# A change to a kernel

A Trainium2 kernel in raw Bass. Each change is traced through the code before it is run; then its result is given, and at the end why.

## The inputs

From the reference program:

~~~python
kernel_name = 'mk_lm_tower_d1_tok_ids768_r4_7f8bb7'
~~~

The reference program's inputs, by name, type and shape:

~~~text
x: int32 [4, 1024]
L0_tok_W: float32 [8000, 192]
L0_attn_ln_w: float32 [192]
L0_attn_ln_b: float32 [192]
L0_attn_in_proj_w: float32 [768, 192]
L0_attn_conv_w: float32 [384, 1, 4]
L0_attn_conv_b: float32 [384]
L0_attn_x_proj_w: float32 [80, 384]
L0_attn_dt_proj_w: float32 [384, 48]
L0_attn_dt_proj_b: float32 [384]
L0_attn_A_log: float32 [384, 16]
L0_attn_D_param: float32 [384]
L0_attn_out_proj_w: float32 [192, 384]
L0_ffn_ln_gamma: float32 [192]
L0_ffn_ln_beta: float32 [192]
L0_ffn_router_w: float32 [192, 8]
L0_ffn_w1: float32 [8, 192, 768]
L0_ffn_w2: float32 [8, 768, 192]
~~~

## The kernel

This version passes the check below. Parts that the changes do not touch are left out, as marked.

~~~python
from contextlib import ExitStack
import numpy as np
import concourse.bass as bass
from concourse import mybir
F32 = mybir.dt.float32
BF16 = mybir.dt.bfloat16
U32 = mybir.dt.uint32
I32 = mybir.dt.int32
ALU = mybir.AluOpType
ACT = mybir.ActivationFunctionType
AX_X = mybir.AxisListType.X
P = 128
VOCAB = 8000
D = 192
DH = D - P
DI = 384
MT = DI // P
N = 16
TAPS = 4
R = 48
BATCH, SEQ = 4, 1024
TOK = BATCH * SEQ
CH = 512
TPC = CH // P
HALVES = SEQ // CH
NCH = TOK // CH
GT = TOK // P
DFF, E = 768, 8
FT = DFF // P
EPS = 1e-5
DT0, B0, C0, XR = 0, 64, 96, 112
CG = 2
ROW_ID, ROW_W, ROW_E, ROW = D, D + 1, D + 3, D + 5
TS = 256
TT = TS // P
LIST = TOK + TS
PAD_ROW = E * LIST
NT = 40
assert (2 * TOK + E * (TS - 1)) // TS < NT and NT % 4 == 0
HALO = TAPS - 1
HS = 4
AHEAD = 3
PAST = 0x7FFFFFFF
EXP_LN = "natural_log_exp_and_others"
ORDER = ["pre CONV2", "post OUT0", "post OUT1", "pre RES0", "pre XP", "pre RES1", "pre DT0", "pre DT1",
         "post TA", "post TB", "pre DT2", "pre RES2", "post LOGITS", "early TA", "early TB", "early IN0",
         "early IN1", "early IN2", "post RANKS", "early CONV0", "early CONV1"]
USES = len(ORDER)
EARLY = [x[6:] for x in ORDER if x.startswith("early ")]
PRE = [x[4:] for x in ORDER if x.startswith("pre ")]
POST = [x[5:] for x in ORDER if x.startswith("post ")]
assert len(ORDER) == len(EARLY) + len(PRE) + len(POST)
EMPTY = ("RANKS",)
FIRST_USE = len(POST) - len(EMPTY)
FIRST_SCAN = 2 * len(EARLY) + len(PRE)
def bank_of(b, i):
    return i % 2, b * USES + i // 2
# ... lines 58 to 71 left out
def post_use(b, r, what):
    if isinstance(b, int) and 2 * b + r >= NCH - 2:
        return bank_of(0, FIRST_SCAN + (NCH - 1) * USES + (2 * b + r - NCH + 2) * len(POST) + POST.index(what))
    return bank_of(b, FIRST_SCAN + (r + 1) * USES + ORDER.index("post " + what))
def settle(eng, passed):
    eng.sem_inc(passed, 1)
def mamba_moe(nc, ids, emb, c128, ident_d, sel_d, before_d, w_in, w_x, w_dt, w_out, router_w, w1, w2,
              out, c_scratch, lists):
    with ExitStack() as ctx:
        def sb(name, shape, dt=F32, stack=ctx):
            return stack.enter_context(nc.sbuf_tensor(name, shape, dt))
        def ps(name, shape, stack=ctx):
            return stack.enter_context(nc.psum_tensor(name, shape, F32))
        def sem(name):
            return ctx.enter_context(nc.semaphore(name))
# ... lines 87 to 91 left out
            def __init__(self, name):
                self.stats = sb(f"{name}_stats", [P, TPC, 6])
                self.mv = sb(f"{name}_mv", [P, TPC, 2])
                self.var_eps = sb(f"{name}_var_eps", [P, TPC])
                self.rstd = sb(f"{name}_rstd", [P, TPC])
                self.stats_done = sem(f"{name}_stats_done")
                self.aggr_done = sem(f"{name}_aggr_done")
                self.var_ready = sem(f"{name}_var_ready")
                self.rstd_done = sem(f"{name}_rstd_done")
                self.norm_done = sem(f"{name}_norm_done")
# ... lines 102 to 114 left out
        passed = sem("passed")
# ... lines 116 to 123 left out
        def cols(width):
            nonlocal at
            v = vec[:, at:at + MT * width].rearrange("p (m k) -> p m k", m=MT)
            at += MT * width
            return v
        conv_w, conv_b, dt_b, d_par, a_log = cols(TAPS), cols(1), cols(1), cols(1), cols(N)
        def layer_norm_stats(dve, w, src, k):
            for i in range(TPC):
                last = nc.vector.bn_stats(w.stats[:, i, :], src[i])
            last.then_inc(w.stats_done, 1)
            dve.wait_ge(w.stats_done, k + 1)
            settle(dve, passed)
            for i in range(TPC):
                last = nc.vector.bn_aggr(w.mv[:, i, :], w.stats[:, i, :])
            last.then_inc(w.aggr_done, 1)
            dve.wait_ge(w.aggr_done, k + 1)
            nc.vector.tensor_scalar(w.var_eps[:, :], w.mv[:, :, 1], EPS, None, ALU.add).then_inc(w.var_ready, 1)
        def layer_norm_power(pool, w, k):
            pool.wait_ge(w.var_ready, k + 1)
            nc.gpsimd.tensor_tensor(w.rstd[:, :], w.var_eps[:, :], minus_half[:, :], ALU.pow)\
                .then_inc(w.rstd_done, 1)
        def layer_norm_apply(dve, w, src, dst, k):
            dve.wait_ge(w.rstd_done, k + 1)
            for i in range(TPC):
                last = nc.vector.tensor_scalar(dst[i], src[i], w.mv[:, i, 0:1], w.rstd[:, i:i + 1],
                                               ALU.subtract, ALU.mult)
            last.then_inc(w.norm_done, 1)
            dve.wait_ge(w.norm_done, k + 1)
        with ExitStack() as mctx:
# ... lines 153 to 181 left out
            before = sb("before", [P, P], F32, mctx)
# ... lines 183 to 257 left out
            def no(b, r):
                return b * 2 + r
            @block.sync
            def _(sp):
                sp.dma_start(ids_sb[:, :], ids).then_inc(ids_in, 16)
                for dst, src in ((vec[:, :], c128), (ident[:, :], ident_d), (sel[:, :, :], sel_d),
                                 (w_in_a[:, :], w_in[0:P, :]), (w_in_b[:, :], w_in[P:D, :]),
                                 (w_x_sb[:, :, :], w_x.rearrange("(m p) r -> p m r", p=P)),
                                 (w_dt_sb[:, :], w_dt), (before[:, :], before_d),
                                 (router_a[:, :], router_w[0:P, :]), (router_b[:, :], router_w[P:D, :]),
                                 (w_out_sb[:, :, :], w_out.rearrange("(m p) r -> p m r", p=P))):
                    sp.dma_start(dst, src).then_inc(weights_in, 16)
                def spread_c(b, r, first=False):
                    c, s = no(b, r), r % 2
                    sp.wait_ge(rows_ready, 2 * c + 2)
                    sp.dma_start(c_scratch[s], c_rows[:, :]).then_inc(c_stored, 16)
                    sp.wait_ge(c_stored, 16 * c + 16)
                    settle(sp, passed)
                    for g in range(N // CG):
                        if not (first and g < 2):
                            sp.wait_ge(hc_ready, c * N + (g - 1) * CG + 2)
                            settle(sp, passed)
                        src = c_scratch[s:s + 1, g * CG:(g + 1) * CG, :].broadcast_to([P, CG, CH])
                        sp.dma_start(c_bc[:, g % 2, :, :], src).then_inc(c_loaded[g % 2], 16)
                def store_residual(b, r):
                    c = no(b, r)
                    sp.wait_ge(residual_added, c + 1)
                    settle(sp, passed)
                    src = h_all[:, bass.ds(c * TPC, TPC), :]
                    sp.dma_start(out[bass.ds(c * CH, CH), :].rearrange("(g p) d -> p g d", p=P), src)\
                        .then_inc(stored, 16)
                spread_c(0, 0, first=True)
                with sp.Fori(0, BATCH - 1) as b:
                    spread_c(b, 1)
                    store_residual(b, 0)
                    spread_c(b, 2)
                    store_residual(b, 1)
                spread_c(BATCH - 1, 1)
                store_residual(BATCH - 1, 0)
                store_residual(BATCH - 1, 1)
                sp.wait_ge(stored, 16 * NCH)
                sp.wait_ge(pad_ready, 1)
                sp.dma_start(lists[PAD_ROW:PAD_ROW + TS, :].rearrange("(i p) d -> p i d", p=P), pad[:, :, :])\
                    .then_inc(padded, 16)
                sp.wait_ge(table_ready, 1)
                for e in range(E):
                    end = sp.value_load(count_i[0:1, e:e + 1], min_val=e * LIST, max_val=e * LIST + TOK)
                    sp.dma_start(lists[bass.ds(end, TS), :].rearrange("(i p) d -> p i d", p=P), pad[:, :, :])\
                        .then_inc(padded, 16)
                sp.wait_ge(padded, 16 * (E + 1))
            @block.gpsimd
            def _(pool):
# ... lines 310 to 322 left out
                for g in range(GT):
                    if g in (0, TPC):
                        pool.wait_ge(h_zero, 1 if g == 0 else 2)
                    if g == 2 * TPC:
                        pool.wait_ge(half_ready, 1)
                    if g >= 2 * TPC and g % 2 == 0 and (g - 2 * TPC) // 2 < 4:
                        layer_norm_power(pool, pre_norm, (g - 2 * TPC) // 2)
                    nc.gpsimd.indirect_dma_start(
                        h_all[:, g, :], None, emb, bass.IndirectOffsetOnAxis(ids_sb[:, g:g + 1].bitcast(U32), 0),
                        bounds_check=VOCAB - 1, oob_is_err=False).then_inc(gathered[min(g // TPC, 2)], 16)
                def scatter(b, r, k):
                    s, choice, i = r % 2, k // TPC, k % TPC
                    nc.gpsimd.indirect_dma_start(
                        lists, bass.IndirectOffsetOnAxis(slot[:, s, choice, i:i + 1], 0), row[:, s, i, :], None,
                        bounds_check=E * LIST - 1, oob_is_err=False).then_inc(scattered[s], 16)
                def scan_chunk(b, r, first=False, last=False):
                    c, s = no(b, r), r % 2
                    for n in range(N):
# ... lines 341 to 378 left out
            def _(act):
# ... lines 380 to 385 left out
                def evacuate(b, r, u, dst, r0=0, r1=P, **kw):
                    k, uses = pre_use(b, r, u)
                    act.wait_ge(filled[k], uses + 1)
                    func = ACT.Identity if kw else ACT.Copy
                    nc.scalar.activation(dst, work[k][r0:r1, :], func, **kw).then_inc(freed[k], 1)
                def post_norm_out(b, r):
                    for what, dst, r1, part in (("TA", xm_a, P, 0), ("TB", xm_b, DH, 1)):
                        k, uses = post_use(b, r, what)
                        act.wait_ge(filled[k], uses + 1)
                        nc.scalar.activation(dst[:, :], work[k][0:r1, :], ACT.Identity,
                                             scale=gamma[part], bias=beta[part]).then_inc(freed[k], 1)
                def router_exp(b, r):
                    act.wait_ge(soft_step, 2 * no(b, r) + 2)
                    nc.scalar.activation(prob[:, 1, :, :], prob[:, 0, :, :], ACT.Exp).then_inc(prob_exp, 1)
                def norm_out(b, r, part):
                    dst, rows = ((xn_a, P), (xn_b, DH))[part]
                    evacuate(b, r, ("TA", "TB")[part], dst[:, :], 0, rows, scale=ln_w[part], bias=ln_b[part])
                def xin_out(b, r, m):
                    if m == 0:
                        act.wait_ge(halo_ready, no(b, r) + 1)
                    evacuate(b, r, f"IN{m}", xin[:, m, HALO:HALO + CH])
                def gres_out(b, r, m):
                    evacuate(b, r, f"RES{m}", gres[:, r % 2, m, :])
                def conv_out(b, r, m):
                    evacuate(b, r, f"CONV{m}", u_sb[:, r % 2, m, :], bias=conv_b[:, m, :])
                def silus(b, r, gate_chunk):
                    k, uses = pre_use(b, r, "CONV2")
                    act.wait_ge(freed[k], uses + 2)
                    nc.scalar.activation(u_sb[:, r % 2, :, :], u_sb[:, r % 2, :, :], ACT.Silu).then_inc(silu_done, 1)
                    if gate_chunk:
                        nc.scalar.activation(gres[:, 1 - r % 2, :, :], gres[:, 1 - r % 2, :, :], ACT.Silu)\
                            .then_inc(silu_done, 1)
                    nc.scalar.preload_act_table_set(EXP_LN)
                def rows_out(b, r):
                    c = no(b, r)
                    k, uses = pre_use(b, r, "XP")
                    act.wait_ge(filled[k], uses + 1)
                    nc.scalar.activation(b_rows[:, :], work[k][B0:B0 + N, :], ACT.Copy).then_inc(rows_ready, 1)
                    if not (isinstance(c, int) and c == 0):
                        act.wait_ge(c_stored, 16 * c)
                    nc.scalar.activation(c_rows[:, :], work[k][C0:C0 + N, :], ACT.Copy).then_inc(rows_ready, 1)
                    evacuate(b, r, "XP", dt_sb[:, :], DT0, DT0 + R)
                def dt_out(b, r, m):
                    evacuate(b, r, f"DT{m}", delta[:, r % 2, m, :], bias=dt_b[:, m, :])
                def softplus_abs(b, r):
                    c, s = no(b, r), r % 2
                    for m in range(MT):
                        k, uses = pre_use(b, r, f"DT{m}")
                        act.wait_ge(freed[k], uses + 2)
                    nc.scalar.activation(du[:, s, :, :], delta[:, s, :, :], ACT.Abs).then_inc(abs_done, 1)
                def softplus_exp(b, r):
                    c, s = no(b, r), r % 2
                    act.wait_ge(abs_done, c + 1)
                    nc.scalar.activation(du[:, s, :, :], du[:, s, :, :], ACT.Exp, scale=-1.0).then_inc(exp_done, 1)
                    act.wait_ge(exp_done, c + 1)
                    nc.scalar.activation(sp_one[:, :, :], du[:, s, :, :], ACT.Copy, bias=1.0).then_inc(one_done, 1)
                def softplus_ln(b, r):
                    act.wait_ge(sp_step, 2 * no(b, r) + 1)
                    nc.scalar.activation(sp_one[:, :, :], sp_one[:, :, :], ACT.Ln).then_inc(ln_done, 1)
                def scan_chunk(b, r, first=False, last=False):
                    c, s = no(b, r), r % 2
                    act.wait_ge(delta_ready, c + 1)
# ... lines 448 to 521 left out
            def _(pe):
                pe.wait_ge(weights_in, 16 * 11)
                pe.wait_ge(diag_ready, 1)
                def claim(use):
                    k, uses = use
                    pe.wait_ge(freed[k], uses + 1)
                    return k
                def moved(b, r, u):
                    k, uses = pre_use(b, r, u)
                    pe.wait_ge(freed[k], uses + 2)
                def turn(b, r, part):
                    pe.wait_ge(pre_norm.norm_done, 2 * no(b, r) + 2)
                    u, c0, rows = (("TA", 0, P), ("TB", P, DH))[part]
                    k = claim(pre_use(b, r, u))
                    settle(pe, passed)
                    for i in range(TPC):
                        mm = nc.tensor.transpose(work[k][0:rows, i * P:(i + 1) * P],
                                                 x1[:, i, c0:c0 + rows], ident[:, :])
                    mm.then_inc(filled[k], 1)
                def project_in(b, r, u, m):
                    if u == "IN0":
                        moved(b, r, "TA")
                        moved(b, r, "TB")
                    k = claim(pre_use(b, r, u))
                    nc.tensor.matmul(work[k][:, :], w_in_a[:, m * P:(m + 1) * P], xn_a[:, :], start=True, stop=False)
                    nc.tensor.matmul(work[k][:, :], w_in_b[:, m * P:(m + 1) * P], xn_b[:, :], start=False, stop=True)\
                        .then_inc(filled[k], 1)
                def convolve(b, r, m):
                    moved(b, r, f"IN{m}")
                    k = claim(pre_use(b, r, f"CONV{m}"))
                    for tap in range(TAPS):
                        mm = nc.tensor.matmul(work[k][:, :], conv_diag[:, m, tap, :], xin[:, m, tap:tap + CH],
                                              start=(tap == 0), stop=(tap == TAPS - 1))
                    mm.then_inc(filled[k], 1)
                def project_x(b, r):
                    c = no(b, r)
                    pe.wait_ge(silu_done, 2 * c + 1)
                    k = claim(pre_use(b, r, "XP"))
                    for m in range(MT):
                        mm = nc.tensor.matmul(work[k][0:XR, :], w_x_sb[:, m, :], u_sb[:, r % 2, m, :],
                                              start=(m == 0), stop=(m == MT - 1))
                    mm.then_inc(filled[k], 1)
                def project_dt(b, r, m):
                    moved(b, r, "XP")
                    k = claim(pre_use(b, r, f"DT{m}"))
                    nc.tensor.matmul(work[k][:, :], w_dt_sb[:, m * P:(m + 1) * P], dt_sb[:, :],
                                     start=True, stop=True).then_inc(filled[k], 1)
                def post_turn(b, r):
                    pe.wait_ge(post_norm.norm_done, 2 * no(b, r) + 2)
                    for what, c0, rows in (("TA", 0, P), ("TB", P, DH)):
                        k = claim(post_use(b, r, what))
                        settle(pe, passed)
                        for i in range(TPC):
                            mm = nc.tensor.transpose(work[k][0:rows, i * P:(i + 1) * P],
                                                     row[:, r % 2, i, c0:c0 + rows], ident[:, :])
                        mm.then_inc(filled[k], 1)
                def route(b, r):
                    for what in ("TA", "TB"):
                        k, uses = post_use(b, r, what)
                        pe.wait_ge(freed[k], uses + 2)
                    k = claim(post_use(b, r, "LOGITS"))
                    for i in range(TPC):
                        for part, (xm, rt) in enumerate(((xm_a, router_a), (xm_b, router_b))):
                            mm = nc.tensor.matmul(work[k][:, i * E:(i + 1) * E], xm[:, i * P:(i + 1) * P], rt[:, :],
                                                  start=(part == 0), stop=(part == 1))
                    mm.then_inc(filled[k], 1)
                def rank(b, r):
                    pe.wait_ge(picked, no(b, r) + 1)
                    k = claim(post_use(b, r, "RANKS"))
                    both = pick[:, 2, :, :].rearrange("p i e -> p (i e)")
                    nc.tensor.matmul(work[k][:, 0:TPC * E], before[:, :], both, start=True, stop=True)
                    nc.tensor.matmul(work[k][:, TPC * E:2 * TPC * E], ones[:, :], both, start=True, stop=True)\
                        .then_inc(filled[k], 1)
                def project_out(b, r, pair):
                    pe.wait_ge(gated, no(b, r) + 1)
                    k = claim(post_use(b, r, f"OUT{pair}"))
                    for i in range(2):
                        t = (2 * pair + i) * P
                        for m in range(MT):
                            mm = nc.tensor.matmul(work[k][:, i * D:(i + 1) * D], yg[:, m, t:t + P],
                                                  w_out_sb[:, m, :], start=(m == 0), stop=(m == MT - 1))
                    mm.then_inc(filled[k], 1)
                def broadcast_b(b, r, n):
                    if n >= N:
                        r, n = r + 1, n - N
                    c = no(b, r)
                    if n == 0:
                        pe.wait_ge(parts_ready, c + 1)
                    pe.wait_ge(dbu_ready, c * N + n + 1)
                    nc.tensor.matmul(b_bc[:, :], sel[:, n, :], b_parts[:, r % 2, :], start=True, stop=True)\
                        .then_inc(b_bc_ready, 1)
                def skip(b, r):
                    c = no(b, r)
                    if not (isinstance(c, int) and c == 0):
                        pe.wait_ge(gated, c)
                    for m in range(MT):
                        nc.tensor.matmul(y_ps[:, m, :], d_diag[:, m, :], u_sb[:, r % 2, m, :], start=True, stop=False)
                def scan_chunk(b, r, first=False, last=False):
                    c = no(b, r)
                    if first:
                        for n in range(AHEAD):
                            broadcast_b(b, r, n)
                    for n in range(N):
# ... lines 625 to 628 left out
                        for m in range(MT):
                            mm = nc.tensor.matmul(y_ps[:, m, :], ident[:, :], hc[:, n % HS, m, :],
                                                  start=False, stop=(n == N - 1))
                        mm.then_inc(hc_added, 1)
                        if n > 0 and not (last and n + AHEAD >= N):
                            broadcast_b(b, r, n + AHEAD)
# ... lines 635 to 703 left out
            def _(dve):
# ... lines 705 to 731 left out
                def norm_source(b, r):
                    return [h_all[:, bass.ds((no(b, r)) * TPC + i, 1), :].rearrange("p a d -> p (a d)")
                            if not isinstance(b, int) else h_all[:, no(b, r) * TPC + i, :] for i in range(TPC)]
                def norm_stats(b, r, step):
                    layer_norm_stats(dve, pre_norm, norm_source(b, r) if step == 0 else x1_tiles, 2 * no(b, r) + step)
                def norm_apply(b, r, step):
                    if step == 0 and not (isinstance(b, int) and no(b, r) == 0):
                        pb, pr = (b, r - 1)
                        k, uses = pre_use(pb, pr, "TB")
                        dve.wait_ge(filled[k], uses + 1)
                    layer_norm_apply(dve, pre_norm, norm_source(b, r) if step == 0 else x1_tiles, x1_tiles,
                                     2 * no(b, r) + step)
                def next_halo(b, r):
                    k, uses = pre_use(b, r - 1, "CONV2")
                    dve.wait_ge(filled[k], uses + 1)
                    settle(dve, passed)
                    if r % 2:
                        nc.vector.tensor_copy(xin[:, :, 0:HALO], xin[:, :, CH:CH + HALO]).then_inc(halo_ready, 1)
                    else:
                        nc.vector.memset(xin[:, :, 0:HALO], 0.0).then_inc(halo_ready, 1)
# ... lines 752 to 767 left out
                def softplus_mid(b, r):
                    c, s = no(b, r), r % 2
                    dve.wait_ge(one_done, c + 1)
                    nc.vector.scalar_tensor_tensor(du[:, s, :, :], sp_one[:, :, :], 1.0, du[:, s, :, :],
                                                   ALU.subtract, ALU.subtract).then_inc(sp_step, 1)
                    dve.wait_ge(sp_step, 2 * c + 1)
                    nc.vector.scalar_tensor_tensor(delta[:, s, :, :], delta[:, s, :, :], 0.0, du[:, s, :, :],
                                                   ALU.max, ALU.subtract).then_inc(sp_step, 1)
                def softplus_end(b, r):
                    c, s = no(b, r), r % 2
                    dve.wait_ge(ln_done, c + 1)
                    dve.wait_ge(sp_step, 2 * c + 2)
                    nc.vector.tensor_tensor(delta[:, s, :, :], delta[:, s, :, :], sp_one[:, :, :], ALU.add)\
                        .then_inc(delta_ready, 1)
                    dve.wait_ge(delta_ready, c + 1)
                    dve.wait_ge(silu_done, 2 * c + 1)
                    nc.vector.tensor_tensor(du[:, s, :, :], delta[:, s, :, :], u_sb[:, s, :, :], ALU.mult)\
                        .then_inc(du_ready, 1)
                def post_norm_source(b, r):
                    if isinstance(b, int):
                        return [h_all[:, no(b, r) * TPC + i, :] for i in range(TPC)]
                    return [h_all[:, bass.ds(no(b, r) * TPC + i, 1), :].rearrange("p a d -> p (a d)")
                            for i in range(TPC)]
                def post_norm_first(b, r):
                    for pair in range(TPC // 2):
                        k, uses = post_use(b, r, f"OUT{pair}")
                        dve.wait_ge(freed[k], uses + 2)
                    settle(dve, passed)
                    layer_norm_stats(dve, post_norm, post_norm_source(b, r), 2 * no(b, r))
                def post_norm_mid(b, r):
                    c = no(b, r)
                    x3_tiles = [x3[:, i, :] for i in range(TPC)]
                    layer_norm_apply(dve, post_norm, post_norm_source(b, r), x3_tiles, 2 * c)
                    h = h_all[:, bass.ds(c * TPC, TPC), :]
                    nc.vector.tensor_tensor(h, h, x3[:, :, :], ALU.add).then_inc(residual_added, 1)
                    layer_norm_stats(dve, post_norm, x3_tiles, 2 * c + 1)
                def post_norm_last(b, r):
                    c, s = no(b, r), r % 2
                    if not (isinstance(c, int) and c == 0):
                        dve.wait_ge(scattered[s], 16 * 2 * TPC * (b + (r + 1) // 2))
                    layer_norm_apply(dve, post_norm, [x3[:, i, :] for i in range(TPC)],
                                     [row[:, s, i, 0:D] for i in range(TPC)], 2 * c + 1)
                def router_max(b, r):
                    c = no(b, r)
                    k, uses = post_use(b, r, "LOGITS")
                    dve.wait_ge(filled[k], uses + 1)
                    logits = work[k][:, 0:TPC * E].rearrange("p (i e) -> p i e", e=E)
                    nc.vector.tensor_reduce(col[:, 0, :], logits, AX_X, ALU.max).then_inc(soft_step, 1)
                    dve.wait_ge(soft_step, 2 * c + 1)
                    nc.vector.tensor_tensor(prob[:, 0, :, :], logits,
                                            col[:, 0, :].unsqueeze(2).broadcast_to([P, TPC, E]),
                                            ALU.subtract).then_inc(soft_step, 1)
                    dve.wait_ge(soft_step, 2 * c + 2)
                    settle(dve, freed[k])
                def choose(b, r):
                    c, s = no(b, r), r % 2
# ... lines 824 to 832 left out
                    dve.wait_ge(t, 8 * c + 3)
                    settle(dve, passed)
                    for i in range(TPC):
                        last = nc.vector.max(top[:, i, :], prob[:, 2, i, :])
                    last.then_inc(t, 1)
                    dve.wait_ge(t, 8 * c + 4)
                    settle(dve, passed)
                    for i in range(TPC):
                        last = nc.vector.max_index(top_i[:, i, :], top[:, i, :], prob[:, 2, i, :])
# ... lines 842 to 860 left out
                def find_slots(b, r):
# ... lines 862 to 874 left out
                    dve.wait_ge(rank_step, 6 * c + 5)
                    settle(dve, freed[k])
                    nc.vector.tensor_tensor(placed[:, :, :, :], pick[:, 0:2, :, :],
                                            place[:, :, :].unsqueeze(1).broadcast_to([P, 2, TPC, E]), ALU.mult)\
# ... lines 879 to 883 left out
                def gate(b, r):
                    c = no(b, r)
                    dve.wait_ge(hc_added, (c + 1) * N + HS)
                    dve.wait_ge(silu_done, 2 * c + (2 if isinstance(c, int) and c == NCH - 1 else 3))
                    nc.vector.tensor_tensor(yg[:, :, :], y_ps[:, :, :], gres[:, r % 2, :, :], ALU.mult)\
                        .then_inc(gated, 1)
                def add_out(b, r, pair):
                    k, uses = post_use(b, r, f"OUT{pair}")
                    dve.wait_ge(filled[k], uses + 1)
                    h = h_all[:, bass.ds(no(b, r) * TPC + 2 * pair, 2), :]
                    nc.vector.tensor_tensor(h, h, work[k][:, 0:2 * D].rearrange("p (a d) -> p a d", a=2),
                                            ALU.add).then_inc(freed[k], 1)
                def scan_chunk(b, r, first=False, last=False):
                    c, s = no(b, r), r % 2
                    dve.wait_ge(du_ready, c + 1)
                    if s == 1:
                        dve.wait_ge(last_saved, (b + 1) * N + 2)
                    for n in range(N):
                        q = c * N + n
                        dve.wait_ge(b_bc_ready, q + 1)
                        if not (first and n == 0):
                            dve.wait_ge(scanned, q * MT)
                        nc.vector.tensor_tensor(
# ... lines 907 to 913 left out
                        for m in range(MT):
                            dve.wait_ge(decay_ready, q * MT + m + 1)
                            init = 0.0 if s == 0 else h_last[:, m, n:n + 1]
                            nc.vector.tensor_tensor_scan(hst[:, n % 2, m, :], decay[m],
                                                         dbu[:, n % 2, m, :], init, ALU.mult, ALU.add)\
                                .then_inc(scanned, 1)
                        if not first and n == 1:
                            gate(b, r - 1)
                        if not first:
                            if n in (4, 5):
                                add_out(b, r - 1, n - 4)
# ... lines 925 to 932 left out
                            if n == 13:
                                choose(b, r - 1)
                        if not last:
                            if n == 3:
                                norm_stats(b, r + 2, 0)
# ... lines 938 to 945 left out
                            if n == 13:
                                softplus_mid(b, r + 1)
                    if not last:
                        softplus_end(b, r + 1)
                    if not first:
                        find_slots(b, r - 1)
                for k in range(2):
# ... lines 953 to 962 left out
                dve.wait_ge(gathered[2], 16 * (GT - 2 * TPC))
                scan_chunk(0, 0, first=True)
                with dve.Fori(0, BATCH - 1) as b:
                    scan_chunk(b, 1)
                    scan_chunk(b, 2)
                scan_chunk(BATCH - 1, 1, last=True)
                gate(BATCH - 1, 1)
                for pair in range(TPC // 2):
# ... lines 971 to 978 left out
                def step(instruction):
                    steps[0] += 1
                    instruction.then_inc(table_step, 1)
                    dve.wait_ge(table_step, steps[0])
# ... lines 983 to 992 left out
                step(nc.vector.scalar_tensor_tensor(
                    fit[:, :, :], tile_no[:, :].unsqueeze(2).broadcast_to([P, NT, E]), 1.0 / TS,
                    tile_end[:, :].unsqueeze(1).broadcast_to([P, NT, E]), ALU.mult, ALU.is_ge))
                step(nc.vector.tensor_reduce(te_f[:, :], fit[:, :, :], AX_X, ALU.add))
                step(nc.vector.tensor_scalar(te_i[:, :], te_f[:, :], float(E - 1), None, ALU.min))
                step(nc.vector.tensor_tensor(fit[:, :, :], te_f[:, :].unsqueeze(2).broadcast_to([P, NT, E]),
                                             expert_no[:, :].unsqueeze(1).broadcast_to([P, NT, E]), ALU.is_equal))
                step(nc.vector.tensor_tensor(fit[:, :, :], fit[:, :, :],
                                             tiles_of[:, :].unsqueeze(1).broadcast_to([P, NT, E]), ALU.mult))
                step(nc.vector.tensor_reduce(row_f[:, :], fit[:, :, :], AX_X, ALU.add))
                step(nc.vector.tensor_scalar(idle[:, :], te_f[:, :], float(E), None, ALU.is_lt))
                step(nc.vector.tensor_tensor(idle[:, :], idle[:, :], tile_no[:, :], ALU.mult))
                step(nc.vector.tensor_tensor(row_f[:, :], row_f[:, :], idle[:, :], ALU.add))
                step(nc.vector.tensor_scalar(idle[:, :], te_f[:, :], float(E), float(PAD_ROW), ALU.is_ge, ALU.mult))
                step(nc.vector.tensor_tensor(row_i[:, :], row_f[:, :], idle[:, :], ALU.add))
                nc.vector.tensor_copy(count_i[:, :], end).then_inc(table_ready, 1)
        with ExitStack() as fctx:
            xt = sb("xt", [P, 4, TT, ROW], F32, fctx)
            xt_a = sb("xt_a", [P, 2, TS], F32, fctx)
            xt_b = sb("xt_b", [DH, 2, TS], F32, fctx)
            w1_a = sb("w1_a", [P, 2, DFF], F32, fctx)
            w1_b = sb("w1_b", [DH, 2, DFF], F32, fctx)
            w2_sb = sb("w2_sb", [P, 2, FT, D], F32, fctx)
            hid = sb("hid", [P, 2, FT, TS], F32, fctx)
            share = sb("share", [P, 2, TT, 2], F32, fctx)
            gate_c = sb("gate_c", [P, 2, TT], F32, fctx)
            ys = sb("ys", [P, 2, TT, D], F32, fctx)
            tr = [ps(f"tr{k}", [P, 2 * TS], fctx) for k in range(2)]
            hp = [ps(f"hp{k}", [P, 2 * TS], fctx) for k in range(2)]
            yp = [ps(f"yp{k}", [P, 2 * TS], fctx) for k in range(2)]
            xt_in = [sem(f"xt_in{k}") for k in range(4)]
            w1_in = [sem(f"w1_in{k}") for k in range(2)]
            w2_in = [sem(f"w2_in{k}") for k in range(2)]
            turned = sem("turned")
            xt_moved = sem("xt_moved")
            hid_filled = sem("hid_filled")
            hid_silu = sem("hid_silu")
            y_filled = sem("y_filled")
            share_done = sem("share_done")
            gate_done = sem("gate_done")
            y_gated = sem("y_gated")
            y_sent = sem("y_sent")
            FP = FT // 2
            block2 = fctx.enter_context(nc.Block())
            @block2.sync
            def _(sp):
                def load_rows(q, i):
                    j = q * 4 + i
                    start = sp.value_load(row_i[0:1, bass.ds(j, 1)], min_val=0, max_val=PAD_ROW)
                    sp.dma_start(xt[:, i % 4, :, :], lists[bass.ds(start, TS), :].rearrange("(i p) d -> p i d", p=P))\
                        .then_inc(xt_in[i % 4], 16)
                def load_w1(q, i):
                    j = q * 4 + i
                    e = sp.value_load(te_i[0:1, bass.ds(j, 1)], min_val=0, max_val=E - 1)
                    e_ = bass.ds(e, 1)
                    sp.dma_start(w1_a[:, i % 2:i % 2 + 1, :], w1[e_, 0:P, :].rearrange("e d f -> d e f"))\
                        .then_inc(w1_in[i % 2], 16)
                    sp.dma_start(w1_b[:, i % 2:i % 2 + 1, :], w1[e_, P:D, :].rearrange("e d f -> d e f"))\
                        .then_inc(w1_in[i % 2], 16)
                def load_w2(q, i):
                    j = q * 4 + i
                    e = sp.value_load(te_i[0:1, bass.ds(j, 1)], min_val=0, max_val=E - 1)
                    sp.dma_start(w2_sb[:, i % 2, :, :],
                                 w2[bass.ds(e, 1), :, :].rearrange("e (f p) d -> p (e f) d", p=P))\
                        .then_inc(w2_in[i % 2], 16)
                load_rows(0, 0)
                load_w1(0, 0)
                load_rows(0, 1)
                load_rows(0, 2)
                load_w2(0, 0)
                load_w1(0, 1)
                load_w2(0, 1)
                def ahead(q, i, first=False, last=False):
                    j = q * 4 + i
                    if not (last and i > 0):
                        if not first:
                            sp.wait_ge(y_sent, j * TT * 16)
                            settle(sp, passed)
                        load_rows(q, i + 3) if i == 0 else load_rows(q + 1, i - 1)
                    if not (last and i >= 2):
                        sp.wait_ge(hid_filled, (j + 1) * FP)
                        settle(sp, passed)
                        load_w1(q, i + 2)
                        sp.wait_ge(y_filled, j + 3)
                        settle(sp, passed)
                        load_w2(q, i + 2)
                for i in range(4):
                    ahead(0, i, first=(i == 0))
                with sp.Fori(1, NT // 4 - 1) as q:
                    for i in range(4):
                        ahead(q, i)
                for i in range(4):
                    ahead(NT // 4 - 1, i, last=True)
            @block2.gpsimd
            def _(pool):
                def send(q, i):
                    j = q * 4 + i
                    for t in range(TT):
                        pool.wait_ge(y_gated, (j * TT) + t + 3)
                        if not (isinstance(j, int) and j * TT + t == 0):
                            pool.wait_ge(y_sent, (j * TT + t) * 16)
                        settle(pool, passed)
                        nc.gpsimd.indirect_dma_start(
                            out, bass.IndirectOffsetOnAxis(xt[:, i, t, ROW_ID:ROW_ID + 1].bitcast(U32), 0),
                            ys[:, i % 2, t, :], None, bounds_check=TOK - 1, oob_is_err=False,
                            compute_op=ALU.add).then_inc(y_sent, 16)
                for i in range(4):
                    send(0, i)
                with pool.Fori(1, NT // 4) as q:
                    for i in range(4):
                        send(q, i)
                pool.wait_ge(y_sent, NT * TT * 16)
            @block2.scalar
            def _(act):
                def move(q, i):
                    j = q * 4 + i
                    act.wait_ge(turned, j + 1)
                    if not (isinstance(j, int) and j < 2):
                        act.wait_ge(hid_filled, (j - 1) * FP)
                    nc.scalar.activation(xt_a[:, i % 2, :], tr[i % 2][:, 0:TS], ACT.Identity,
                                         scale=gamma[0], bias=beta[0])
                    nc.scalar.activation(xt_b[:, i % 2, :], tr[i % 2][0:DH, TS:2 * TS], ACT.Identity,
                                         scale=gamma[1], bias=beta[1]).then_inc(xt_moved, 1)
                def silu(q, i):
                    j = q * 4 + i
                    act.wait_ge(y_filled, j + 1)
                    for f in range(FP):
                        act.wait_ge(hid_filled, j * FP + f + 1)
                        nc.scalar.activation(hid[:, i % 2, 2 * f:2 * f + 2, :], hp[(i * FP + f) % 2][:, :], ACT.Silu)\
                            .then_inc(hid_silu, 1)
                move(0, 0)
                move(0, 1)
                silu(0, 0)
                move(0, 2)
                silu(0, 1)
                with act.Fori(0, NT // 4 - 1) as q:
                    for i in range(4):
                        move(q, i + 3) if i == 0 else move(q + 1, i - 1)
                        silu(q, i + 2) if i < 2 else silu(q + 1, i - 2)
                move(NT // 4 - 1, 3)
                silu(NT // 4 - 1, 2)
                silu(NT // 4 - 1, 3)
            @block2.tensor
            def _(pe):
                def turn(q, i):
                    j = q * 4 + i
                    pe.wait_ge(xt_in[i], q * 16 + 16)
                    pe.wait_ge(xt_moved, j + 1)
                    settle(pe, passed)
                    for t in range(TT):
                        nc.tensor.transpose(tr[i % 2][:, t * P:(t + 1) * P], xt[:, i, t, 0:P], ident[:, :])
                        mm = nc.tensor.transpose(tr[i % 2][0:DH, TS + t * P:TS + (t + 1) * P], xt[:, i, t, P:D],
                                                 ident[:, :])
                    mm.then_inc(turned, 1)
                def first_product(q, i):
                    j = q * 4 + i
                    pe.wait_ge(xt_moved, j + 3)
                    pe.wait_ge(w1_in[i % 2], (q * 2 + i // 2 + 1) * 32)
                    for f in range(FT):
                        if f % 2 == 0:
                            pe.wait_ge(hid_silu, j * FP + f // 2 + 1)
                        h = hp[(i * FP + f // 2) % 2][:, (f % 2) * TS:(f % 2 + 1) * TS]
                        nc.tensor.matmul(h, w1_a[:, i % 2, f * P:(f + 1) * P], xt_a[:, i % 2, :],
                                         start=True, stop=False)
                        mm = nc.tensor.matmul(h, w1_b[:, i % 2, f * P:(f + 1) * P], xt_b[:, i % 2, :],
                                              start=False, stop=True)
                        if f % 2:
                            mm.then_inc(hid_filled, 1)
                def second_product(q, i):
                    j = q * 4 + i
                    pe.wait_ge(w2_in[i % 2], (q * 2 + i // 2 + 1) * 16)
                    pe.wait_ge(hid_silu, (j + 1) * FP + 2)
                    pe.wait_ge(y_gated, j * TT + 1)
                    for t in range(TT):
                        for f in range(FT):
                            mm = nc.tensor.matmul(yp[i % 2][:, t * D:(t + 1) * D], hid[:, i % 2, f, t * P:(t + 1) * P],
                                                  w2_sb[:, i % 2, f, :], start=(f == 0), stop=(f == FT - 1))
                    mm.then_inc(y_filled, 1)
                def at_tile(stage, q, i):
                    stage(q, i) if i < 4 else stage(q + 1, i - 4)
                turn(0, 0)
                turn(0, 1)
                first_product(0, 0)
                with pe.Fori(0, NT // 4 - 1) as q:
                    for i in range(4):
                        at_tile(turn, q, i + 2)
                        at_tile(first_product, q, i + 1)
                        second_product(q, i)
                q = NT // 4 - 1
                for i in range(4):
                    if i < 2:
                        turn(q, i + 2)
                    if i < 3:
                        first_product(q, i + 1)
                    second_product(q, i)
            @block2.vector
            def _(dve):
                for reads in (xt_moved, hid_silu, y_filled, y_gated):
                    nc.vector.sem_inc(reads, 2)
                def weigh(q, i):
                    j = q * 4 + i
                    dve.wait_ge(xt_in[i], q * 16 + 16)
                    nc.vector.scalar_tensor_tensor(share[:, i % 2, :, :], xt[:, i, :, ROW_E:ROW_E + 2],
                                                   te_f[:, bass.ds(j, 1)], xt[:, i, :, ROW_W:ROW_W + 2],
                                                   ALU.is_equal, ALU.mult).then_inc(share_done, 1)
                    dve.wait_ge(share_done, j + 1)
                    nc.vector.tensor_reduce(gate_c[:, i % 2, :], share[:, i % 2, :, :], AX_X, ALU.add)\
                        .then_inc(gate_done, 1)
                    dve.wait_ge(gate_done, j + 1)
                    dve.wait_ge(y_filled, j + 3)
                    if not (isinstance(j, int) and j < 2):
                        dve.wait_ge(y_sent, (j - 1) * TT * 16)
                    for t in range(TT):
                        nc.vector.tensor_scalar(ys[:, i % 2, t, :], yp[i % 2][:, t * D:(t + 1) * D],
                                                gate_c[:, i % 2, t:t + 1], None, ALU.mult).then_inc(y_gated, 1)
                for i in range(4):
                    weigh(0, i)
                with dve.Fori(1, NT // 4) as q:
                    for i in range(4):
                        weigh(q, i)
def kernel(**inputs):
    import ml_dtypes
    import concourse.bacc as bacc
    from concourse.bass_utils import run_bass_kernel_spmd
    a = {k: np.asarray(v) for k, v in inputs.items()}
    def tiles(x, fill=P):
        x = x.reshape(x.shape[0], -1)
        return x.reshape(-1, P, x.shape[1]).transpose(1, 0, 2).reshape(P, -1)
    def halves(x):
        v = np.zeros((P, 2), np.float32)
        v[:, 0] = x[:P]
        v[:DH, 1] = x[P:]
        return v
    c128 = np.concatenate(
# ... lines 1227 to 1239 left out
    arrays = {
# ... lines 1241 to 1250 left out
        "router_w": a["L0_ffn_router_w"],
        "w1": a["L0_ffn_w1"],
        "w2": a["L0_ffn_w2"],
    }
    nc = bacc.Bacc("TRN2", target_bir_lowering=False, num_devices=1)
    fed, args = {}, []
    for name, x in arrays.items():
        fed[name] = np.ascontiguousarray(x)
        args.append(nc.dram_tensor(name, x.shape, mybir.dt.from_np(x.dtype), kind="ExternalInput").ap())
    out = nc.dram_tensor("out", (TOK, D), F32, kind="ExternalOutput").ap()
    c_scratch = nc.dram_tensor("c_scratch", (HALVES, N, CH), F32, kind="Internal").ap()
    lists = nc.dram_tensor("lists", ((E * LIST + TS), ROW), F32, kind="Internal").ap()
# ... lines 1263 to 1266 left out
~~~

## The check

Each version is built for the chip and then run in the instruction-level simulator with its race detector on. The run must end, and the outputs must be finite and agree with the reference within bounds. A version can fail by a data race, a semaphore race, a deadlock, NaN or inf, wrong values, a read of memory that it has not written, or a refusal by the build. The simulator fills memory that was never written with NaN and refuses most reads of bytes that still belong to an earlier tile. The race detector takes semaphore waits and drains, with what follows from them, as order. Queue order serves between TensorE's matmuls and transposes, except in the row-tile case below; on another engine it does not order a compute instruction's write after an earlier compute instruction's read, whatever the distance. It also counts as data races, when nothing orders them, two engines on one PSUM bank and 32-partition quadrant, reads included; two matmuls from different row tiles of one tiling mode into one bank and quadrant; and two Pool instructions in which different Q7 cores both read or both write the same 16 partitions, the cores being counted from each operand's start partition. A wait on an engine's compute instruction covers its earlier compute instructions. Most reads of SBUF or PSUM bytes last written under another tensor's name are refused, padding included.

## Change 1, to the kernel above

~~~diff
--- before.py
+++ after.py
@@ -1010,9 +1010,9 @@
             xt = sb("xt", [P, 4, TT, ROW], F32, fctx)
             xt_a = sb("xt_a", [P, 2, TS], F32, fctx)
             xt_b = sb("xt_b", [DH, 2, TS], F32, fctx)
-            w1_a = sb("w1_a", [P, 2, DFF], F32, fctx)
-            w1_b = sb("w1_b", [DH, 2, DFF], F32, fctx)
-            w2_sb = sb("w2_sb", [P, 2, FT, D], F32, fctx)
+            w1_a = sb("w1_a", [P, 4, DFF], F32, fctx)
+            w1_b = sb("w1_b", [DH, 4, DFF], F32, fctx)
+            w2_sb = sb("w2_sb", [P, 4, FT, D], F32, fctx)
             hid = sb("hid", [P, 2, FT, TS], F32, fctx)
             share = sb("share", [P, 2, TT, 2], F32, fctx)
             gate_c = sb("gate_c", [P, 2, TT], F32, fctx)
@@ -1021,8 +1021,8 @@
             hp = [ps(f"hp{k}", [P, 2 * TS], fctx) for k in range(2)]
             yp = [ps(f"yp{k}", [P, 2 * TS], fctx) for k in range(2)]
             xt_in = [sem(f"xt_in{k}") for k in range(4)]
-            w1_in = [sem(f"w1_in{k}") for k in range(2)]
-            w2_in = [sem(f"w2_in{k}") for k in range(2)]
+            w1_in = [sem(f"w1_in{k}") for k in range(4)]
+            w2_in = [sem(f"w2_in{k}") for k in range(4)]
             turned = sem("turned")
             xt_moved = sem("xt_moved")
             hid_filled = sem("hid_filled")
@@ -1045,44 +1045,32 @@
                     j = q * 4 + i
                     e = sp.value_load(te_i[0:1, bass.ds(j, 1)], min_val=0, max_val=E - 1)
                     e_ = bass.ds(e, 1)
-                    sp.dma_start(w1_a[:, i % 2:i % 2 + 1, :], w1[e_, 0:P, :].rearrange("e d f -> d e f"))\
-                        .then_inc(w1_in[i % 2], 16)
-                    sp.dma_start(w1_b[:, i % 2:i % 2 + 1, :], w1[e_, P:D, :].rearrange("e d f -> d e f"))\
-                        .then_inc(w1_in[i % 2], 16)
+                    sp.dma_start(w1_a[:, i:i + 1, :], w1[e_, 0:P, :].rearrange("e d f -> d e f"))\
+                        .then_inc(w1_in[i], 16)
+                    sp.dma_start(w1_b[:, i:i + 1, :], w1[e_, P:D, :].rearrange("e d f -> d e f"))\
+                        .then_inc(w1_in[i], 16)
                 def load_w2(q, i):
                     j = q * 4 + i
                     e = sp.value_load(te_i[0:1, bass.ds(j, 1)], min_val=0, max_val=E - 1)
-                    sp.dma_start(w2_sb[:, i % 2, :, :],
+                    sp.dma_start(w2_sb[:, i, :, :],
                                  w2[bass.ds(e, 1), :, :].rearrange("e (f p) d -> p (e f) d", p=P))\
-                        .then_inc(w2_in[i % 2], 16)
-                load_rows(0, 0)
-                load_w1(0, 0)
-                load_rows(0, 1)
-                load_rows(0, 2)
-                load_w2(0, 0)
-                load_w1(0, 1)
-                load_w2(0, 1)
-                def ahead(q, i, first=False, last=False):
+                        .then_inc(w2_in[i], 16)
+                for j in range(4):
+                    load_rows(0, j)
+                    load_w1(0, j)
+                    load_w2(0, j)
+                def ahead(q, i):
                     j = q * 4 + i
-                    if not (last and i > 0):
-                        if not first:
-                            sp.wait_ge(y_sent, j * TT * 16)
-                            settle(sp, passed)
-                        load_rows(q, i + 3) if i == 0 else load_rows(q + 1, i - 1)
-                    if not (last and i >= 2):
-                        sp.wait_ge(hid_filled, (j + 1) * FP)
-                        settle(sp, passed)
-                        load_w1(q, i + 2)
-                        sp.wait_ge(y_filled, j + 3)
-                        settle(sp, passed)
-                        load_w2(q, i + 2)
-                for i in range(4):
-                    ahead(0, i, first=(i == 0))
-                with sp.Fori(1, NT // 4 - 1) as q:
+                    sp.wait_ge(y_filled, j - 1)
+                    settle(sp, passed)
+                    load_w1(q, i)
+                    load_w2(q, i)
+                    sp.wait_ge(y_sent, (j - 3) * TT * 16)
+                    settle(sp, passed)
+                    load_rows(q, i)
+                with sp.Fori(1, NT // 4) as q:
                     for i in range(4):
                         ahead(q, i)
-                for i in range(4):
-                    ahead(NT // 4 - 1, i, last=True)
             @block2.gpsimd
             def _(pool):
                 def send(q, i):
@@ -1147,26 +1135,26 @@
                 def first_product(q, i):
                     j = q * 4 + i
                     pe.wait_ge(xt_moved, j + 3)
-                    pe.wait_ge(w1_in[i % 2], (q * 2 + i // 2 + 1) * 32)
+                    pe.wait_ge(w1_in[i], (q + 1) * 32)
                     for f in range(FT):
                         if f % 2 == 0:
                             pe.wait_ge(hid_silu, j * FP + f // 2 + 1)
                         h = hp[(i * FP + f // 2) % 2][:, (f % 2) * TS:(f % 2 + 1) * TS]
-                        nc.tensor.matmul(h, w1_a[:, i % 2, f * P:(f + 1) * P], xt_a[:, i % 2, :],
+                        nc.tensor.matmul(h, w1_a[:, i, f * P:(f + 1) * P], xt_a[:, i % 2, :],
                                          start=True, stop=False)
-                        mm = nc.tensor.matmul(h, w1_b[:, i % 2, f * P:(f + 1) * P], xt_b[:, i % 2, :],
+                        mm = nc.tensor.matmul(h, w1_b[:, i, f * P:(f + 1) * P], xt_b[:, i % 2, :],
                                               start=False, stop=True)
                         if f % 2:
                             mm.then_inc(hid_filled, 1)
                 def second_product(q, i):
                     j = q * 4 + i
-                    pe.wait_ge(w2_in[i % 2], (q * 2 + i // 2 + 1) * 16)
+                    pe.wait_ge(w2_in[i], (q + 1) * 16)
                     pe.wait_ge(hid_silu, (j + 1) * FP + 2)
                     pe.wait_ge(y_gated, j * TT + 1)
                     for t in range(TT):
                         for f in range(FT):
                             mm = nc.tensor.matmul(yp[i % 2][:, t * D:(t + 1) * D], hid[:, i % 2, f, t * P:(t + 1) * P],
-                                                  w2_sb[:, i % 2, f, :], start=(f == 0), stop=(f == FT - 1))
+                                                  w2_sb[:, i, f, :], start=(f == 0), stop=(f == FT - 1))
                     mm.then_inc(y_filled, 1)
                 def at_tile(stage, q, i):
                     stage(q, i) if i < 4 else stage(q + 1, i - 4)
@@ -1175,15 +1163,15 @@
                 first_product(0, 0)
                 with pe.Fori(0, NT // 4 - 1) as q:
                     for i in range(4):
+                        at_tile(first_product, q, i + 1)
                         at_tile(turn, q, i + 2)
-                        at_tile(first_product, q, i + 1)
                         second_product(q, i)
                 q = NT // 4 - 1
                 for i in range(4):
+                    if i < 3:
+                        first_product(q, i + 1)
                     if i < 2:
                         turn(q, i + 2)
-                    if i < 3:
-                        first_product(q, i + 1)
                     second_product(q, i)
             @block2.vector
             def _(dve):
~~~

### Trace

1. Hunks, in order.
   - Tensors: `w1_a`, `w1_b` and `w2_sb` go from 2 slots to 4.
   - Semaphores: `w1_in` and `w2_in` go from 2 to 4.
   - Sync: `load_w1` and `load_w2` use slot `i`. The prologue loads tiles 0 to 3 whole. `ahead` now waits on `y_filled` and `y_sent` only, and runs for q = 1 to 9.
   - Tensor: `first_product` and `second_product` read slot `i` and wait `(q + 1) * 32` and `(q + 1) * 16`.
   - Tensor loop and tail: `first_product` of tile j+1 now comes before `turn` of tile j+2.

2. Space. Growth per partition is 2·768·4 = 6144 bytes each for `w1_a` and `w1_b`, and 2·6·192·4 = 9216 for `w2_sb`, 21504 in all. The tensors of `fctx` come to:
   - `xt` 6304, `xt_a` and `xt_b` 4096
   - weights 12288 + 12288 + 18432 = 43008
   - `hid` 12288, `share` 32, `gate_c` 16, `ys` 3072

   That is 68816 bytes. The outer tensors are partly unprinted, so the full total cannot be formed. `fctx` opens after `mctx` closes. The Trainium skill's SBUF page gives about 208 KiB usable per partition, and nothing printed brings the sum near it. Four more semaphores are added; their full count is not printed either.

3. Slots and operands. i runs 0 to 3, so `w1_a[:, i:i + 1, :]` stays within 4. The matmul operands are still fp32 SBUF slices with the same partitions, `P` and `DH`. All four slots are written under their own names by the prologue, and each reader waits on the slot's own semaphore: `w1_in[i]` reaches 32 after both DMAs of trip 0, and `(q + 1) * 32` at q = 0 is 32. `w2_in[i]` reaches 16 and the wait is 16. These counts agree.

4. Can `ahead` overwrite a live weight slot? Tile j = 4 writes slot 0, last read by tile 0. `dve` puts 2 on `y_filled` at the start, so `sp.wait_ge(y_filled, j - 1)` at 3 needs one second product, that of tile 0. Tile 0's first product is earlier on the tensor queue. At j = 39 the value 38 needs 36 second products, tiles 0 to 35, and slot 3 was last used by tile 35. That closes the question.

5. Can `load_rows` overwrite live rows? At j = 4 the wait is `(j - 3) * TT * 16` = 32, both scatters of tile 0, which read `ROW_ID` from `xt` slot 0. Those scatters wait on `y_gated`, hence on `weigh(0)` and on its `y_filled` wait, with `turn(0)` earlier still on the tensor queue. Every reader of slot 0 is covered.

6. Now the tensor order. Before: turn 0, turn 1, first 0, turn 2, first 1, second 0. After: turn 0, turn 1, first 0, first 1, turn 2, second 0. The scalar queue is unchanged: move 0, move 1, silu 0, move 2, silu 1, then move 3, silu 2. Question: does first 1 need anything from the scalar engine that stands behind move 2?

7. Values for tile 0. FT = 6, so FP = 3. `hid_silu` starts at 2 through `dve`. `first_product(0, 0)` waits for 1, 2 and 3 at f = 0, 2, 4. The third needs one silu. `silu(0, 0)` follows move 0 and move 1, which need `turned` at 1 and 2; turn 0 and turn 1 supply that, their `xt_moved` waits being 1 and 2 against the initial 2. `y_filled` >= 1 holds from the initial 2. The first silu needs `hid_filled` >= 1, which the f = 1 matmul gives. Tile 0 completes, `hid_filled` reaches 3 and all three silus run, so `hid_silu` reaches 5.

8. Values for tile 1. `pe.wait_ge(xt_moved, j + 3)` asks for 4, and moves 0 and 1 give 2 + 2 = 4. The `hid_silu` waits `j * FP + f // 2 + 1` are 4, 5 and 6. The first two are met by 5. At f = 4 the value 6 needs a fourth silu, the first of `silu(0, 1)`.

9. Where is that fourth silu? On the scalar engine it stands after `move(0, 2)`, which begins with `act.wait_ge(turned, j + 1)` at 3. `turned` stands at 2. The third increment comes from `turn(0, 2)`, now after `first_product(0, 1)` in the tensor program: `at_tile(first_product, q, i + 1)` precedes `at_tile(turn, q, i + 2)`. So:
   - tensor at f = 4 waits for `hid_silu` >= 6;
   - scalar waits for `turned` >= 3 before it can issue the silu that would supply 6;
   - the increment to 3 lies behind the tensor wait.

10. Does anything break that cycle? The only other increment of `hid_silu` is the `nc.vector.sem_inc(reads, 2)`, already counted. `turned` is raised only in `turn`. The Trainium skill's PSUM page says ScalarE queues are strict FIFO, and its TensorE page allows only LDWEIGHTS to be pulled ahead, with MATMULs kept in program order; each transpose here is also behind a queued wait. No reordering can release either side.

11. The other engines stop as well. Vector needs `y_filled` >= 3 in `weigh(0, 0)`, and second 0 never runs. Pool needs `y_gated` >= 3. Sync stands in `ahead(1, 0)` at `y_filled` >= 3. None of them could raise `turned` or `hid_silu` anyway.

12. Weighing. The new weight slots and loads are ordered by the lines in steps 3 to 5, and no race is found among accesses reached before the stop. The swap of `turn` and `first_product` produces a cycle at tile 1, the first trip of the tensor loop, on every schedule, since it depends on counts alone. Left-out lines belong to the first block and the host code and do not touch it. The forecast is that the run stops with tensor and scalar waiting on each other.

Verdict before the run: it deadlocks (chance of passing: 2 in 100).

### Result

The version deadlocked.

~~~text
DeadlockException: Deadlock detected!
simulate(): machine quiescent with 25 timeline(s) still parked — deadlock:
  Core 0: PE waits for ACT, ACT waits for PE.
  The program has branches, so an instruction said to be still to come may never run.
  Core 0: PE is stuck at I-6343 (Matmult, kernel.py:1143): hid_silu (Sem182) is 5 and must be >= 6. ACT I-6146 (Activation, kernel.py:1109) would add 1, but comes 4 instructions after I-6141, where ACT is stuck; 20 more instructions would add to it.
  Core 0: ACT is stuck at I-6141 (EventSemaphore, just before kernel.py:110
~~~

## Trying a fix

Step 9 found it: PE's I-6343 is the f = 4 matmul of `first_product(0, 1)`, with `hid_silu` 5 of 6. ACT's I-6146 is the missing silu; ACT stands at I-6141, likely `move(0, 2)`'s `turned` wait, whose numbers are cut off. Moving each silu ahead keeps the tensor order.

~~~diff
--- before.py
+++ after.py
@@ -1112,12 +1112,12 @@
                 move(0, 1)
                 silu(0, 0)
-                move(0, 2)
                 silu(0, 1)
                 with act.Fori(0, NT // 4 - 1) as q:
                     for i in range(4):
-                        move(q, i + 3) if i == 0 else move(q + 1, i - 1)
+                        move(q, i + 2) if i < 2 else move(q + 1, i - 2)
                         silu(q, i + 2) if i < 2 else silu(q + 1, i - 2)
+                move(NT // 4 - 1, 2)
+                silu(NT // 4 - 1, 2)
                 move(NT // 4 - 1, 3)
-                silu(NT // 4 - 1, 2)
                 silu(NT // 4 - 1, 3)
             @block2.tensor
~~~

Silu j+1 now precedes move j+2, matching first j+1 before turn j+2. The loop covers tiles 2 to 37 and the tail 38 and 39, so every count is unchanged. Silu j+1 needs second j-1, already issued; move j+2 still waits for first j. The risk is a fault behind the stop in the four-slot loads, but their waits cover the old readers. A pass is likely. Chance of passing: 91 in 100.

The patched version passed the check.

The pass confirms that the scalar order was the missing half; it was not run on a chip. The patch cures the fault and keeps the whole change. "Moving each silu ahead" is too wide: `silu(0, 0)` and tile 39's silu keep their places. It gives up `move` j+2 ahead of `silu` j+1. Turning back the tensor swap, in loop and tail, would also mend it.

## Why change 1 failed

The deciding rule is the code's semaphore arithmetic on in-order queues, which the Trainium skill's PSUM and TensorE pages give. Before the change, `turn(0, 2)` stood ahead of `first_product(0, 1)`, so `move(0, 2)` could pass before the tensor engine needed a silu of tile 1. With the patch, `silu(0, 1)` needs no increment from `turn(0, 2)`: the cycle is gone, not hidden. A chip would hang too (not run).

The trace in hindsight. The forecast was right. Steps 8 and 9 decided it: the `f = 4` wait is one silu short, and that silu stands behind the `turned` wait of `move(0, 2)`. Step 12 places the left-out lines too narrowly: some set up what the second block also uses, such as `ident`, `gamma` and `te_f`, though every wait and increment of the cycle is printed. Step 2's open space total is settled by the runs: the failing version was built and simulated, and the patched version passes with the same tensors. That pass also shows no fault in the slot reuse of steps 4 and 5. The left-out lines did not carry the verdict.

To carry over. When two stages are swapped on one engine, recount each wait of the stage moved forward and check that the other engine's supplier does not itself wait, in its own queue or through another engine, for an increment that the stage moved back has yet to give.
